# A change to a kernel

A Trainium2 kernel in raw Bass. Each change is traced through the code before it is run; then its result is given, and at the end why.

## The inputs

From the reference program:

~~~python
kernel_name = 'mk_vit_tower_postln_d1_tok_img768_r4_3446f7'
~~~

The reference program's inputs, by name, type and shape:

~~~text
x: float32 [64, 3, 128, 128]
L0_tok_patch_w: float32 [192, 3, 16, 16]
L0_tok_patch_b: float32 [192]
L0_tok_ln_g: float32 [192]
L0_tok_ln_b: float32 [192]
L0_tok_qkv_w: float32 [192, 576]
L0_tok_qkv_b: float32 [576]
L0_tok_proj_w: float32 [192, 192]
L0_tok_proj_b: float32 [192]
L0_tok_ff1_w: float32 [192, 768]
L0_tok_ff1_b: float32 [768]
L0_tok_ff2_w: float32 [768, 192]
L0_tok_ff2_b: float32 [192]
L0_attn_w_qkv: float32 [192, 576]
L0_attn_b_qkv: float32 [576]
L0_attn_w_proj: float32 [192, 192]
L0_attn_b_proj: float32 [192]
L0_ffn_Wg: float32 [3, 192]
L0_ffn_W1: float32 [3, 192, 768]
L0_ffn_b1: float32 [3, 768]
L0_ffn_W2: float32 [3, 768, 192]
L0_ffn_b2: float32 [3, 192]
~~~

## The kernel

This version passes the check below. Parts that the changes do not touch are left out, as marked.

~~~python
from contextlib import ExitStack
import numpy as np
import concourse.bass as bass
from concourse import mybir
F32 = mybir.dt.float32
F32R = mybir.dt.float32r
BF16 = mybir.dt.bfloat16
F16 = mybir.dt.float16
I32 = mybir.dt.int32
ACT = mybir.ActivationFunctionType
ALU = mybir.AluOpType
AX = mybir.AxisListType
P = 128
IMGS, TOK = 64, 64
D, FF, NH, DH = 192, 768, 12, 16
FA, FB = 128, 64
TILE = 512
NT = IMGS * TOK // TILE
# ... lines 19 to 48 left out
def product_fm(nc, out, w, cols, x, last=True):
    wah, wal, wbh, wbl = w
    xah, xal, xb = x
    nc.tensor.matmul(out, wah[:, cols], xah, start=True, stop=False)
    nc.tensor.matmul(out, wah[:, cols], xal, start=False, stop=False)
    nc.tensor.matmul(out, wal[:, cols], xah, start=False, stop=False)
    nc.tensor.matmul(out, wbh[:, cols], xb, start=False, stop=False)
    return nc.tensor.matmul(out, wbl[:, cols], xb, start=False, stop=last)
def product_tm(nc, out, x, w, cols, last=True):
    wah, wal, wbh, wbl = w
    xah, xal, xb = x
    nc.tensor.matmul(out, xah, wah[:, cols], start=True, stop=False)
    nc.tensor.matmul(out, xah, wal[:, cols], start=False, stop=False)
    nc.tensor.matmul(out, xal, wah[:, cols], start=False, stop=False)
    nc.tensor.matmul(out, xb, wbh[:, cols], start=False, stop=False)
    return nc.tensor.matmul(out, xb, wbl[:, cols], start=False, stop=last)
# ... lines 65 to 82 left out
def patch_stage(nc, stored, patches, w_patch, rows, ident_d, state_out):
    OWN = 4
    with ExitStack() as ctx:
# ... lines 86 to 95 left out
        half = m.sb("half", [P, BLK], F32)
# ... lines 97 to 99 left out
        ve = m.sb("ve", [P, BLK], F32)
        mark = m.sb("mark", [P, 1], F32)
        rstd = m.sb("rstd", [P, BLK], F32)
# ... lines 103 to 112 left out
        s_st, s_ag, s_ve, s_rs, s_z, s_x0, s_dup = (m.sem(n) for n in
            ("stats", "aggr", "var_eps", "rstd", "centered", "x0_ready", "x0_dup"))
        s_tr, s_oh, s_ol = m.sem("transposed"), m.sem("out_hi"), m.sem("out_lo")
        s_st_out = stored
        with nc.Block() as block:
# ... lines 118 to 137 left out
            def _(pool):
                nc.gpsimd.memset(half[:], -0.5).then_inc(s_half, 1)
                pool.wait_ge(s_half, 1)
                def split(t, u):
                    need(pool, s_emb, BLK * (t - 1))
                    for k, c in enumerate(range(OWN, PC, 2)):
                        pool.wait_ge(s_hi, PC // 2 * t + c // 2 + 1)
                        nc.gpsimd.tensor_tensor(xl[:, u, c:c + 2], raw[:, u, c:c + 2], xh[:, u, c:c + 2].bitcast(F32),
                                                ALU.subtract).then_inc(s_lo_pool, 1)
                def factor(t):
                    pool.wait_ge(s_ve, t + 1)
                    need(pool, s_x0, BLK * t)
                    nc.gpsimd.tensor_tensor(rstd[:], ve[:], half[:], ALU.pow).then_inc(s_rs, 1)
                def store(t, u):
                    pool.wait_ge(s_oh, 2 * t + 2)
                    pool.wait_ge(s_ol, 2 * t + 2)
# ... lines 154 to 167 left out
            def _(act):
# ... lines 169 to 173 left out
                def duplicate(t):
                    act.wait_ge(s_x0, BLK * t + BLK)
                    need(act, s_tr, 2 * t)
                    nc.scalar.copy(x0[:, :, P + FB:], x0[:, :, P:P + FB]).then_inc(s_dup, 1)
                def finish(t, u):
                    act.wait_ge(s_tr, 2 * t + 2)
                    need(act, s_st_out[u], 8 * (t - u))
                    nc.scalar.copy(out[:, u, 0], tr[:, 0]).then_inc(s_oh, 1)
                    nc.scalar.copy(out[:, u, 2], tr[:, 1]).then_inc(s_oh, 1)
# ... lines 183 to 194 left out
            def _(dve):
                def split(t, u):
                    need(dve, s_emb, BLK * (t - 1))
                    for k, c in enumerate(range(0, OWN, 2)):
                        dve.wait_ge(s_hi, 3 * t + k + 1)
                        nc.vector.tensor_tensor(xl[:, u, c:c + 2], raw[:, u, c:c + 2],
                                                xh[:, u, c:c + 2].bitcast(F32), ALU.subtract).then_inc(s_lo, 1)
                def normalize(t, u):
                    dve.wait_ge(s_emb, BLK * t + BLK)
                    nc.vector.tensor_tensor(y[:], emb[u][:, :, 0:D],
                                            cst[:, 0].unsqueeze(1).broadcast_to([P, BLK, D]), ALU.add).then_inc(s_y, 1)
# ... lines 206 to 214 left out
                    nc.vector.tensor_scalar(ve[:], mv[:, :, 1], EPS, None, ALU.add).then_inc(s_ve, 1)
                    for b in range(BLK):
                        nc.vector.scalar_tensor_tensor(out=z[:, b], in0=y[:, b], scalar=mv[:, b, 0:1], in1=cst[:, 1],
                                                       op0=ALU.subtract, op1=ALU.mult).then_inc(s_z, 1)
                    dve.wait_ge(s_rs, t + 1)
                    need(dve, s_tr, 2 * t)
                    for b in range(BLK):
                        dve.wait_ge(s_z, BLK * t + b + 1)
                        nc.vector.scalar_tensor_tensor(out=x0[:, b, 0:D], in0=z[:, b], scalar=rstd[:, b:b + 1],
                                                       in1=cst[:, 2], op0=ALU.mult, op1=ALU.add).then_inc(s_x0, 1)
                def finish(t, u):
                    dve.wait_ge(s_oh, 2 * t + 1)
                    nc.vector.tensor_tensor(out[:, u, 1], tr[:, 0], out[:, u, 0].bitcast(F32),
                                            ALU.subtract).then_inc(s_ol, 1)
                    dve.wait_ge(s_oh, 2 * t + 2)
                    low = out[FB:P, u, 2]
                    nc.vector.tensor_tensor(low, tr[FB:P, 1], low.bitcast(F32), ALU.subtract).then_inc(s_ol, 1)
# ... lines 232 to 240 left out
                nc.vector.tensor_tensor(wl[:], wraw[:], wh[:].bitcast(F32), ALU.subtract).then_inc(s_wl, 1)
                dve.wait_ge(s_const, 48)
                nc.vector.tensor_tensor(cst[:, 2], cst[:, 2], lnb[:], ALU.add).then_inc(s_pos, 1)
# ... lines 244 to 246 left out
            def _(pe):
# ... lines 248 to 264 left out
                def transpose(t, u):
                    pe.wait_ge(s_dup, t + 1)
                    need(pe, s_oh, 2 * t)
                    need(pe, s_ol, 2 * t)
# ... lines 269 to 278 left out
def ff_stage(nc, stored, name, state_in, state_out, w_ff, b_ff, ident_d, residual, operands=None, experts=None):
    LAG, HB = 3, 4
    RING = 6
    with ExitStack() as ctx:
# ... lines 283 to 300 left out
        s_oh, s_ol = m.sem("out_hi"), m.sem("out_lo")
# ... lines 302 to 320 left out
        def w1(f):
            a, b = slice(CH * f, CH * f + P), slice(CH * f + P, CH * f + 2 * P)
# ... lines 323 to 331 left out
        with nc.Block() as block:
# ... lines 333 to 384 left out
            def _(pool):
# ... lines 386 to 390 left out
                def store(t, u):
                    if with_piece(t):
# ... lines 393 to 395 left out
                        nc.gpsimd.tensor_tensor(el[:, 0:n], eraw[:, 0:n], eh[:, 0:n].bitcast(F32), ALU.subtract).then_inc(s_el, 1)
                    pool.wait_ge(s_oh, 2 * t + 2)
                    pool.wait_ge(s_ol, 2 * t + 2)
# ... lines 399 to 409 left out
            def _(act):
# ... lines 411 to 414 left out
                def finish(t, u):
                    act.wait_ge(s_ff2, NC * t + NC)
                    need(act, s_st[u], 8 * (t - u))
                    nc.scalar.activation(out[:, u, 0], acc[u][0][:], ACT.Identity, bias=bias[:, NC:NC + 1]).then_inc(s_oh, 1)
                    nc.scalar.activation(out[:, u, 2], acc[u][1][:], ACT.Identity, bias=bias[:, NC + 1:]).then_inc(s_oh, 1)
# ... lines 420 to 437 left out
            def _(dve):
                for f in range(NC):
                    dve.wait_ge(s_wh, f + 1)
                    nc.vector.tensor_tensor(chunk(wl, f), chunk(wraw, f), chunk(wh, f).bitcast(F32), ALU.subtract).then_inc(s_wl, 1)
# ... lines 442 to 444 left out
                def finish(t, u):
                    dve.wait_ge(s_oh, 2 * t + 1)
                    nc.vector.scalar_tensor_tensor(out=out[:, u, 1], in0=acc[u][0][:], scalar=bias[:, NC:NC + 1],
                                                   in1=out[:, u, 0].bitcast(F32), op0=ALU.add,
                                                   op1=ALU.subtract).then_inc(s_ol, 1)
                    dve.wait_ge(s_oh, 2 * t + 2)
                    low = out[FB:P, u, 2]
                    nc.vector.scalar_tensor_tensor(out=low, in0=acc[u][1][FB:P], scalar=bias[FB:P, NC + 1:],
                                                   in1=low.bitcast(F32), op0=ALU.add, op1=ALU.subtract).then_inc(s_ol, 1)
                def body(t, u):
                    if isinstance(t, int) and t == NT:
                        return finish(t - 1, 1 - u)
                    for f in range(NC):
# ... lines 458 to 462 left out
                        nc.vector.tensor_tensor(gl[:, n % RING], g[:, n % HB], gh[:, n % RING].bitcast(F32),
                                                ALU.subtract).then_inc(s_gl, 1)
# ... lines 465 to 468 left out
            def _(pe):
                def second(t, u, f):
                    n = NC * u + f
                    pe.wait_ge(s_gl, NC * t + f + 1)
                    if f == 0:
                        need(pe, s_ol, 2 * (t - 1))
                        need(pe, s_oh, 2 * (t - 1))
# ... lines 476 to 489 left out
                def body(t, u):
# ... lines 491 to 495 left out
                    for f in range(NC):
# ... lines 497 to 500 left out
                        product_fm(nc, hid[n % HB][:], w1(f), slice(0, P),
# ... lines 502 to 507 left out
def att_stage(nc, stored, s_kp, name, state_in, state_res, w_att, cols_d, ident_d, state_out=None, rows_d=None, sel_d=None,
              hidden=None, means=None, operands=None, preload=()):
    normed = state_out is None
    WP = D if normed else 2 * P
    WQ = 3 * P + D
    PLACED = [16 * 16, 16 * 4, 16 * 10]
    LASTS = NT * BLK
    with ExitStack() as ctx:
# ... lines 516 to 520 left out
        cols = m.sb("cols", [P, 7], F32)
        idf = m.sb("idf", [P, P], F32)
        idh = m.sb("idh", [P, P], F16)
        idr = m.sb("idr", [P, 2, D if normed else P], F32R)
        neg = m.sb("neg", [P, P], F32R)
        one = m.sb("one", [P, 1], BF16)
# ... lines 527 to 543 left out
        pp = m.ps("pp", [P, TILE])
# ... lines 545 to 547 left out
        s_one, s_pl, s_pre = m.sem("one"), m.sems("kq_placed", 3), m.sem("preloaded")
# ... lines 549 to 552 left out
        s_t, s_th, s_tl, s_pv, s_rc, s_nm = (m.sem(n) for n in
            ("e_transposed", "et_hi", "et_lo", "pv", "recip", "normed"))
        s_ot, s_oth, s_otl, s_pj = m.sem("o_transposed"), m.sem("ot_hi"), m.sem("ot_lo"), m.sem("projected")
        s_oh, s_ol = m.sem("out_hi"), m.sem("out_lo")
        s_st = stored
        if normed:
# ... lines 559 to 563 left out
            ve = m.sb("ve", [P, 1], F32)
            mark = m.sb("mark", [P, 1], F32)
            half = m.sb("half", [P, 1], F32)
            rstd = m.sb("rstd", [P, 1], F32)
            out = m.sb("out", [P, 2, D], F32)
            s_y, s_bs, s_ag, s_ve, s_rt, s_mm, s_half = (m.sem(n) for n in
                ("y", "stats", "aggr", "var_eps", "rstd", "mean", "half"))
# ... lines 571 to 581 left out
        idraw = m.sb("idraw", [P, 2 * (D if normed else P)], F32)[:]
# ... lines 583 to 590 left out
        def value_of(t, j):
            if j == 1 and not (isinstance(t, int) and not 1 <= t < NT):
                return t, 1
            if j == 3 and not (isinstance(t, int) and t >= NT - 1):
                return t + 1, 0
            return None
        def value_before(t, j):
            if j in (0, 2) and not (isinstance(t, int) and not 1 <= t < NT):
                return t, j // 2
            return None
        def project_of(t, u, j):
            if j == 3 and not (isinstance(t, int) and t >= NT - 2):
                return t + 2, u, 0
            if j < 2 and not (isinstance(t, int) and t >= NT - 1):
                return t + 1, 1 - u, j + 1
            return None
        def out_of(t, j):
            if normed or j not in (0, 3):
                return None
            if isinstance(t, int) and not (1 <= t <= NT if j == 3 else 2 <= t <= NT + 1):
                return None
            return 2 * (t - 1) if j == 3 else 2 * (t - 2) + 1
# ... lines 613 to 630 left out
        with nc.Block() as block:
            @block.sync
            def _(sp):
# ... lines 634 to 636 left out
                sp.dma_start(cols[:], cols_d).then_inc(s_c0, 16)
# ... lines 638 to 641 left out
                if normed:
# ... lines 643 to 647 left out
                def made(t, j):
                    n = 3 * t + j + 1
                    sp.wait_ge(s_qkl, n if isinstance(t, int) else sp.snap(n))
                def place_first(t, u):
                    read = BLK * (t - 1)
                    need(sp, s_sc, read if isinstance(t, int) else sp.snap(read))
                    made(t, 0)
                    place_k(sp, u, 0, 0, 0, s_pl[0])
                    place_k(sp, u, 0, 1, TOK, s_pl[0])
                def place_rest(t, u):
                    made(t, 1)
                    place_q(sp, u, 1, 0, 0, s_pl[1])
                    place_q(sp, u, 1, 1, TOK, s_pl[1])
                    if not at_start(t):
                        made(t, 2)
# ... lines 663 to 667 left out
                def load_res(t, u):
                    need(sp, s_pj, (t - 1) * (4 if normed else 2))
# ... lines 670 to 676 left out
                        place_rest(t + 1, 1 - u)
                    load_res(t, u)
                place_first(0, 0)
                place_rest(0, 0)
                body(0, 0)
                body(1, 1)
                with sp.Fori(0, 2) as i:
                    body(2 * i + 2, 0)
                    body(2 * i + 3, 1)
                body(6, 0)
                body(7, 1)
                if preload:
                    sp.wait_ge(s_pre, 16 * len(preload))
            @block.gpsimd
            def _(pool):
                nc.gpsimd.memset(one[:], 1.0).then_inc(s_one, 1)
                pool.wait_ge(s_one, 1)
                pool.wait_ge(s_qkl, 3)
                place_k(pool, 0, 2, 2, 0, s_kp)
                place_q(pool, 0, 2, 2, TOK, s_kp)
                if normed:
                    nc.gpsimd.memset(half[:], -0.5).then_inc(s_half, 1)
                    pool.wait_ge(s_half, 1)
                def second_rest(t, v):
                    pool.wait_ge(s_vb2, 2 * t + v + 1)
                    nc.gpsimd.tensor_tensor(vr[:, 1], vr[:, 0], vt[:, v, :, 1], ALU.subtract).then_inc(s_vr2, 1)
                def same(i):
                    ones = one[TOK * i:TOK * i + TOK].unsqueeze(2).unsqueeze(3).broadcast_to([TOK, 6, HP, DH])
                    return lambda dst, src: nc.gpsimd.tensor_tensor(dst, src, ones, ALU.mult)
                def place_own(n, t, u, v, i):
                    if i == 1 and n is not None:
                        need(pool, s_el, n + 1 if not (isinstance(n, int) and n >= LASTS) else LASTS)
                    if i == 1 and n is None:
                        pool.wait_ge(s_vr2, v + 1)
                    place_values(same(i), t, u, v, i, i, s_vpp)
                    if i == 1:
                        pool.wait_ge(s_vpp, 4 * t + 2 * v + 2)
# ... lines 714 to 733 stand in the diff
                        pool.dma_start(hidden[bass.ds((n - 4) * P, P), :], out[:, j % 2]).then_inc(s_st[j % 2], 16)
                    if j == 0 and out_of(t, j) is not None:
                        pool.wait_ge(s_oh, 2 * (t - 1))
                        pool.wait_ge(s_ol, 2 * (t - 1))
                        pool.dma_start(state_out[:, :, bass.ds((t - 2) * TILE, TILE)], out[:, 0].bitcast(F32)).then_inc(s_st[0], 16)
                for v in range(2):
                    second_rest(0, v)
                    await_values(pool, 0, v)
                    for i in range(2):
                        place_own(None, 0, 0, v, i)
                tiles(pool, lambda t, u: [slot(t, u, j) for j in range(BLK)], NT, 2)
                if not normed:
                    slot(NT + 1, (NT + 1) % 2, 0)
                if normed:
                    pool.wait_ge(s_st[0], 16 * LASTS // 2)
                    pool.wait_ge(s_st[1], 16 * LASTS // 2)
                else:
                    pool.wait_ge(s_st[0], 16 * NT)
            @block.scalar
            def _(act):
                for k in range(WCH):
                    act.wait_ge(s_w[k], 16)
                    nc.scalar.copy(part(wh, k), part(wraw, k)).then_inc(s_wh, 1)
                act.wait_ge(s_c0, 16)
                def project(t, u, j):
                    act.wait_ge(s_qk, 3 * t + j + 1)
                    need(act, s_pl[j], placed(t - 1, j))
                    if j == 2 and isinstance(t, int) and t == 1:
                        act.wait_ge(s_kp, PLACED[2])
                    nc.scalar.activation(ks[:, j, :, 0], projected(t, j)[:].rearrange("p (i n) -> p i n", i=2), ACT.Identity, bias=cols[:, j:j + 1]).then_inc(s_qkh, 1)
                def value_first(t, v):
                    k = 2 * t + v
                    src = pv[:, 0:2 * D].rearrange("p (b d) -> p b d", b=2)
                    act.wait_ge(s_v, k + 1)
                    need(act, s_vpa, 2 * (k - 1))
                    need(act, s_vpp, 2 * (k - 1))
                    nc.scalar.copy(vt[:, v, :, 0], src).then_inc(s_va, 1)
                def value_second(t, v):
                    act.wait_ge(s_vr, 2 * t + v + 1)
                    nc.scalar.copy(vt[:, v, :, 1], vr[:, 0]).then_inc(s_vb2, 1)
                def value_third(t, v):
                    act.wait_ge(s_vr2, 2 * t + v + 1)
                    nc.scalar.copy(vt[:, v, :, 2], vr[:, 1]).then_inc(s_vc, 1)
                def place_other(t, v, u):
                    await_values(act, t, v)
                    for i in range(2):
                        place_values(nc.scalar.copy, t, u, v, i, 1 - i, s_vpa)
                def slot(t, u, j):
                    n = BLK * t + j
                    made = out_of(t, j)
                    if made is not None:
                        act.wait_ge(s_pj, made + 1)
                        if j == 3:
                            need(act, s_st[0], 16 * (t - 1))
                        a = 0 if j == 3 else 1
                        nc.scalar.activation(out[:, 0, 2 * a], pp[:], ACT.Identity, bias=cols[:, 5 + a:6 + a]).then_inc(s_oh, 1)
                    if not (isinstance(n, int) and not 3 <= n < LASTS + 3):
                        act.wait_ge(s_ot, n - 2)
                        ou = u if j == 3 else 1 - u
                        at = slice(P * ((j + 1) % 4), P * ((j + 1) % 4) + P)
                        need(act, s_pj, (4 * (t - 1) if normed else 2 * (t - 1)) if not (isinstance(n, int) and n < 8) else 0)
                        nc.scalar.activation(ot[:, ou, 0, at], po[:, 0:P], ACT.Identity, bias=cols[:, 3:4]).then_inc(s_oth, 1)
# ... lines 796 to 805 stand in the diff
                        nc.scalar.activation(ee[:, j % 2], sc[:, 0:SC], ACT.Exp, scale=DH ** -0.5).then_inc(s_ex, 1)
                        act.wait_ge(s_ex, n + 1)
                        need(act, s_t, n - 1)
                        nc.scalar.copy(eh[:, j % 2], ee[:, j % 2]).then_inc(s_eh, 1)
                    if not (isinstance(n, int) and not 1 <= n < LASTS + 1):
# ... lines 811 to 816 stand in the diff
                        value_first(t + 1, 0)
                    if j == 0 and not (isinstance(t, int) and not 1 <= t < NT):
                        value_first(t, 1)
                for j in range(3):
                    project(0, 0, j)
                act.wait_ge(s_c, 64 if normed else 32)
                nc.scalar.copy(idr[:].rearrange("p a b -> p (a b)"), idraw).then_inc(s_id, 1)
                nc.scalar.copy(idh[:], idf[:]).then_inc(s_id, 1)
                nc.scalar.mul(neg[:], idf[:], -1.0).then_inc(s_id, 1)
                for v in range(2):
                    value_first(0, v)
                    value_second(0, v)
                    value_third(0, v)
                    place_other(0, v, 0)
                project(1, 1, 0)
                tiles(act, lambda t, u: [slot(t, u, j) for j in range(BLK)], NT, 2)
                if not normed:
                    slot(NT + 1, (NT + 1) % 2, 0)
            @block.vector
            def _(dve):
                for k in range(WCH):
                    dve.wait_ge(s_wh, k + 1)
                    nc.vector.tensor_tensor(part(wl, k), part(wraw, k), part(wh, k).bitcast(F32), ALU.subtract).then_inc(s_wl, 1)
                def project(t, u, j):
                    dve.wait_ge(s_qkh, 3 * t + j + 1)
                    need(dve, s_pl[j], placed(t - 1, j))
                    if j == 2 and isinstance(t, int) and t == 1:
                        dve.wait_ge(s_kp, PLACED[2])
                    nc.vector.scalar_tensor_tensor(out=ks[:, j, :, 1], in0=projected(t, j)[:].rearrange("p (i n) -> p i n", i=2),
                                                   scalar=cols[:, j:j + 1], in1=ks[:, j, :, 0].bitcast(F32), op0=ALU.add,
                                                   op1=ALU.subtract).then_inc(s_qkl, 1)
                def rest(t, v):
                    k = 2 * t + v
                    src = pv[:, 0:2 * D].rearrange("p (b d) -> p b d", b=2)
                    dve.wait_ge(s_va, k + 1)
                    need(dve, s_vr2, k)
                    nc.vector.tensor_tensor(vr[:, 0], src, vt[:, v, :, 0], ALU.subtract).then_inc(s_vr, 1)
                def slot(t, u, j):
                    n = BLK * t + j
                    with_norm = normed and not (isinstance(n, int) and not 4 <= n < LASTS + 4)
                    c = n - 3
                    if with_norm:
                        need(dve, s_oh, c - 1)
                        dve.wait_ge(s_pj, c)
                        nc.vector.tensor_tensor(y[:], pp[:, 0:D], rows[:], ALU.add).then_inc(s_y, 1)
                        dve.wait_ge(s_y, c)
                        nc.vector.bn_stats(st[:], y[:]).then_inc(s_bs, 1)
                        dve.wait_ge(s_bs, c)
                        nc.vector.memset(mark[:], 0.0)
# ... lines 866 to 879 stand in the diff
                        nc.vector.tensor_reduce(mx[:], s3, AX.X, ALU.max).then_inc(s_mx, 1)
                    if not (isinstance(n, int) and not 3 <= n < LASTS + 3):
                        dve.wait_ge(s_oth, 2 * (n - 2))
                        ou = u if j == 3 else 1 - u
                        at = slice(P * ((j + 1) % 4), P * ((j + 1) % 4) + P)
                        nc.vector.scalar_tensor_tensor(out=ot[:, ou, 1, at], in0=po[:, 0:P], scalar=cols[:, 3:4],
                                                       in1=ot[:, ou, 0, at].bitcast(F32), op0=ALU.add,
                                                       op1=ALU.subtract).then_inc(s_otl, 1)
# ... lines 888 to 907 stand in the diff
                        sums = po[:, 0:HP * 2 * VW].rearrange("p (h i w) -> p h i w", h=HP, i=2)[:, :, 0, 2 * DH:]
                        nc.vector.reciprocal(rs[:].rearrange("p (h c) -> p h c", c=2), sums).then_inc(s_rc, 1)
                        dve.wait_ge(s_rc, n - 1)
                        for i in range(2):
                            r = slice(TOK * i, TOK * i + TOK)
                            pr = po[r, 0:HP * 2 * VW].rearrange("p (h i w) -> p h i w", h=HP, i=2)[:, :, i]
                            nc.vector.tensor_tensor(o[r, 0:D].rearrange("p (h c d) -> p h c d", h=HP, c=2),
                                                    pr[:, :, 0:2 * DH].rearrange("p h (c d) -> p h c d", c=2),
                                                    rs[r].rearrange("p (h c) -> p h c", c=2).unsqueeze(3).broadcast_to([TOK, HP, 2, DH]),
                                                    ALU.mult).then_inc(s_nm, 1)
                dve.wait_ge(s_c0, 16)
                for j in range(3):
                    project(0, 0, j)
                for v in range(2):
                    rest(0, v)
                project(1, 1, 0)
                dve.wait_ge(s_c, 64 if normed else 32)
                tiles(dve, lambda t, u: [slot(t, u, j) for j in range(BLK)], NT, 2)
                if not normed:
                    slot(NT + 1, (NT + 1) % 2, 0)
                if normed:
                    dve.wait_ge(s_mm, LASTS)
                    nc.vector.tensor_copy(means[:, 0:IMGS], sc[:, SC:SC + IMGS]).then_inc(s_me, 1)
                    nc.vector.tensor_copy(means[0:FB, IMGS:2 * IMGS], sc[0:FB, SC + IMGS:SC + 2 * IMGS]).then_inc(s_me, 1)
            @block.tensor
            def _(pe):
                def project(t, u, j):
                    xs = (x[:, u, 0], x[:, u, 1], x[:, u, 2])
                    if j == 0:
                        need(pe, s_x[u], 8 * (t - u) + 16)
                    first = isinstance(t, int) and t == 0
                    need(pe, s_qkl, j - 1 if first else 3 * t + j)
                    to = projected(t, j)[:].rearrange("p (i s n) -> p i s n", i=2, n=TOK)
                    product_fm(nc, to, WK, slice(P * j, P * j + P), tuple(by_image(k) for k in xs)).then_inc(s_qk, 1)
                def values(t, u, v):
                    need(pe, s_vr, 2 * t + v)
                    for b in range(2):
                        at = P * (2 * v + b)
                        rows_ = tuple(x[:, u, k, at:at + P] for k in range(3))
                        last = product_tm(nc, pv[:, D * b:D * b + D], rows_, WV, slice(0, D))
                    last.then_inc(s_v, 1)
# ... lines 949 to 953 left out
                        if at_start(t):
                            pe.wait_ge(s_kp, PLACED[2])
                    need(pe, s_ex, n)
                    for g in range(3):
                        o_ = sc[:, 4 * TOK * g:4 * TOK * g + 4 * TOK]
                        qh, ql = (q[:, u, g, k, P * j:P * j + P] for k in range(2))
                        kh, kl = (kb[:, u, g, :, k, TOK * j:TOK * j + TOK] for k in range(2))
                        nc.tensor.matmul(o_, qh, kh, start=g != 1, stop=False, skip_group_check=True)
                        nc.tensor.matmul(o_, qh, kl, start=False, stop=False, skip_group_check=True)
                        last = nc.tensor.matmul(o_, ql, kh, start=False, stop=True, skip_group_check=True)
                    last.then_inc(s_sc, 1)
                def less_max(n):
                    pe.wait_ge(s_mx, n + 1)
                    for h, k in ((0, HA), (HA, NH)):
                        last = nc.tensor.matmul(sc[:, TOK * h:TOK * k], neg[:], mx[:, h:k].unsqueeze(2).broadcast_to([P, k - h, TOK]),
                                                start=False, stop=True, skip_group_check=True)
                    last.then_inc(s_sub, 1)
                def image_means(n, j):
                    need(pe, s_ex, n if not (isinstance(n, int) and n > LASTS) else LASTS)
                    pe.wait_ge(s_oh, n - 4)
                    src = out[:, (j - 1) % 2]
                    c = SC + 2 * (n - 5)
                    nc.tensor.matmul(sc[:, bass.ds(c, 2)], src[:, 0:P], sel[:], start=True, stop=True)
                    nc.tensor.matmul(sc[0:FB, bass.ds(c + IMGS, 2)], src[:, P:D], sel[:], start=True,
                                     stop=True).then_inc(s_mm, 1)
                def slot(t, u, j):
                    n = BLK * t + j
                    if normed and not (isinstance(n, int) and n < 5):
                        image_means(n, j)
                    if not (isinstance(t, int) and t >= NT):
                        scores(t, u, j)
                    if not (isinstance(n, int) and not 3 <= n < LASTS + 3):
                        pe.wait_ge(s_nm, 2 * (n - 2))
                        nc.tensor.transpose(po[:, 0:P], o[:, 0:FA], idf[:])
                        last = nc.tensor.transpose(po[0:FB, P:2 * P], o[:, FA:D], idf[:])
                        last.then_inc(s_ot, 1)
                    if project_of(t, u, j):
# ... lines 991 to 1000 stand in the diff
                        need(pe, s_tl, n - 1)
                        for e, src in ((0, eh), (1, el)):
# ... lines 1003 to 1008 stand in the diff
                        pe.wait_ge(s_tl, n - 1)
                        need(pe, s_otl, 2 * (n - 2))
                        if jj == 0 or jj == 2:
                            tt = (t if j >= 2 else t - 1)
                            pe.wait_ge(s_vpp, 4 * tt + 2 * (jj // 2) + 2)
                            pe.wait_ge(s_vpa, 4 * tt + 2 * (jj // 2) + 2)
                        for hp in range(HP):
                            o_ = po[:, 2 * VW * hp:2 * VW * hp + 2 * VW].rearrange("p (i w) -> p i w", i=2)
                            terms = [(0, 0), (0, 1), (0, 2), (1, 0), (1, 1)]
                            for k, (e, v) in enumerate(terms):
                                last = nc.tensor.matmul(o_, et[:, j % 2, e, P * hp:P * hp + P], vb[:, uu, :, 3 * jj + v, hp],
                                                        start=k == 0, stop=k == len(terms) - 1)
                        last.then_inc(s_pv, 1)
                    if not normed and j >= 2 and not at_start(t):
                        a, uu = j - 2, 1 - u
                        pe.wait_ge(s_otl, 2 * BLK * t)
                        need(pe, s_ol, 2 * (t - 1) + a)
                        if a == 0:
                            need(pe, s_res[uu], 8 * (t - 1 - uu) + 16)
                        product_fm(nc, pp[:], WO, slice(P * a, P * a + P), (ot[:, uu, 0], ot[:, uu, 1], ot[:, uu, 2]), last=False)
                        if a == 0:
                            nc.tensor.matmul(pp[:], idr[:, 0], res[:, uu, 0], start=False, stop=False)
                            nc.tensor.matmul(pp[:], idr[:, 0], res[:, uu, 1], start=False, stop=True).then_inc(s_pj, 1)
                        else:
                            nc.tensor.matmul(pp[:], idr[:, 1], res[:, uu, 2], start=False, stop=True).then_inc(s_pj, 1)
                    if normed:
                        if not (isinstance(n, int) and not 3 <= n < LASTS + 3):
                            uu, at = (u if j == 3 else 1 - u), slice(P * ((j + 1) % 4), P * ((j + 1) % 4) + P)
                            pe.wait_ge(s_otl, 2 * (n - 2))
                            need(pe, s_y, n - 3)
                            if j == 3:
                                need(pe, s_res[uu], 8 * (t - uu) + 16)
                            product_tm(nc, pp[:, 0:D], tuple(ot[:, uu, k, at] for k in range(3)), WO, slice(0, D), last=False)
                            nc.tensor.matmul(pp[:, 0:D], res[:, uu, 0, at], idr[:, 0], start=False, stop=False)
                            nc.tensor.matmul(pp[:, 0:D], res[:, uu, 1, at], idr[:, 0], start=False, stop=False)
                            nc.tensor.matmul(pp[:, 0:D], res[:, uu, 2, at], idr[:, 1], start=False, stop=True).then_inc(s_pj, 1)
                for j in range(3):
                    pe.wait_ge(s_wl, 1 if j == 0 else 2)
                    project(0, 0, j)
                pe.wait_ge(s_wl, WCH)
                for v in range(2):
                    values(0, 0, v)
                project(1, 1, 0)
                pe.wait_ge(s_id, 3)
                tiles(pe, lambda t, u: [slot(t, u, j) for j in range(BLK)], NT, 2)
                if normed:
                    image_means(LASTS + 4, 0)
def route_stage(nc, means, wg, C, hidden, lists, weights):
    with ExitStack() as ctx:
# ... lines 1058 to 1069 left out
        before, image = C[0:IMGS, 0:IMGS], C[0:IMGS, IMGS:IMGS + 1]
# ... lines 1071 to 1073 left out
        with nc.Block() as block:
# ... lines 1075 to 1084 left out
            def _(dve):
# ... lines 1086 to 1095 left out
                step(v.tensor_scalar(e3[:, 0], ps[0:IMGS, 0:NE], s1[:, 0:1], None, ALU.subtract))
                dve.wait_ge(s_e, 1)
                step(v.tensor_reduce(s1[:, 1:2], e3[:, 1], AX.X, ALU.add))
# ... lines 1099 to 1102 left out
                step(v.tensor_scalar(e3[:, 4], e3[:, 3], -1.0, 1.0, ALU.mult, ALU.add))
# ... lines 1104 to 1111 left out
                step(v.tensor_reduce(cnt[:, 1], gt[:], AX.X, ALU.add))
                step(v.memset(cnt[:, 2], 0.0))
                step(v.tensor_copy(cnt[:, 2, 1:2], cnt[:, 1, 0:1]))
                step(v.tensor_tensor(cnt[:, 2, 2:3], cnt[:, 1, 0:1], cnt[:, 1, 1:2], ALU.add))
                step(v.scalar_tensor_tensor(out=e3[:, 6], in0=cnt[0:IMGS, 2], scalar=float(GRP), in1=ps[0:IMGS, 2 * P:2 * P + NE],
                                            op0=ALU.mult, op1=ALU.add))
                step(v.tensor_tensor(e3[:, 7], e3[:, 6], onehot, ALU.mult))
                step(v.tensor_reduce(s1[:, 5:6], e3[:, 7], AX.X, ALU.add))
# ... lines 1120 to 1122 left out
                step(v.tensor_scalar(row[:, 0], pr[0:1, P:P + SLOTS], -1.0, 1.0, ALU.mult, ALU.add))
                step(v.scalar_tensor_tensor(out=row[:, 1], in0=row[:, 0], scalar=float(IMGS), in1=pr[0:1, 0:SLOTS],
                                            op0=ALU.mult, op1=ALU.add))
                step(v.tensor_tensor(row[:, 2], row[:, 0], slots[0:1], ALU.mult))
                step(v.tensor_tensor(row[:, 3], row[:, 1], row[:, 2], ALU.add))
# ... lines 1128 to 1130 left out
                step(v.scalar_tensor_tensor(out=lists[:, 2 * SLOTS:], in0=slots[0:1, 0:NB], scalar=cnt[0:1, 2, 2:3],
                                            in1=row[:, 0, 0:NB], op0=ALU.is_ge, op1=ALU.add))
                for i in range(2):
                    r = slice(TOK * i, TOK * i + TOK)
                    step(v.tensor_copy(weights[r], pr[r, 2 * P:2 * P + SLOTS].rearrange("p (k c) -> p k c", c=2)[:, :, i]))
            @block.tensor
            def _(pe):
                nc.tensor.matmul(ps[0:IMGS, 0:NE], means[:, 0:IMGS], wg[:, 0], start=True, stop=False)
                nc.tensor.matmul(ps[0:IMGS, 0:NE], means[0:FB, IMGS:2 * IMGS], wg[0:FB, 1], start=False, stop=True).then_inc(s_p, 1)
# ... lines 1140 to 1146 left out
def moe_stage(nc, stored, hidden, lists, weights, first, second, ident_d, out_d):
    UN = 4
    HB, RING = 2, 2 * NC
    with ExitStack() as ctx:
# ... lines 1151 to 1165 left out
        ve = m.sb("ve", [P, BLK], F32)
        half = m.sb("half", [P, BLK], F32)
        mark = m.sb("mark", [P, 1], F32)
        rstd = m.sb("rstd", [P, BLK], F32)
# ... lines 1170 to 1173 left out
        s_id, s_half, s_end = m.sem("ident"), m.sem("half"), m.sem("last_rows_stored")
# ... lines 1175 to 1179 left out
        s_wc, s_ya, s_yb, s_bs, s_ag, s_ve, s_rt, s_o = (m.sem(n) for n in
            ("weight", "biased", "added", "stats", "aggr", "var_eps", "rstd", "out_ready"))
# ... lines 1182 to 1208 left out
        with nc.Block() as block:
# ... lines 1210 to 1239 left out
            def _(pool):
                nc.gpsimd.memset(half[:], -0.5).then_inc(s_half, 1)
                pool.wait_ge(s_half, 1)
                def body(b, r):
# ... lines 1244 to 1246 left out
                    pool.wait_ge(s_ve, p + 1)
                    nc.gpsimd.tensor_tensor(rstd[:], ve[:], half[:], ALU.pow).then_inc(s_rt, 1)
# ... lines 1249 to 1292 left out
            def _(dve):
                def ready(b, r):
                    u = r % 2
                    dve.wait_ge(s_xh, 2 * b + 1)
                    nc.vector.tensor_tensor(xs[:, u, 1], tr[:, 0], xs[:, u, 0].bitcast(F32), ALU.subtract).then_inc(s_xl, 1)
                    dve.wait_ge(s_xh, 2 * b + 2)
                    low = xs[FB:P, u, 2]
                    nc.vector.tensor_tensor(low, tr[FB:P, 1], low.bitcast(F32), ALU.subtract).then_inc(s_xl, 1)
                def finish(b, r):
# ... lines 1302 to 1304 left out
                    for j in range(BLK):
# ... lines 1306 to 1308 left out
                        nc.vector.tensor_tensor(yc[:], acc[j][:, D:2 * D], w2[:, u, 2 * NC * D:].bitcast(F32), ALU.add).then_inc(s_yc, 1)
                        dve.wait_ge(s_yc, c)
                        nc.vector.tensor_tensor(ya[:], acc[j][:, 0:D], yc[:], ALU.add).then_inc(s_ya, 1)
                        dve.wait_ge(s_ya, c + BLK)
                        nc.vector.scalar_tensor_tensor(out=yb[:, j], in0=ya[:], scalar=wc[:, j:j + 1], in1=xt[:, r, j, 0:D],
                                                       op0=ALU.mult, op1=ALU.add).then_inc(s_yb, 1)
# ... lines 1315 to 1320 left out
                    nc.vector.tensor_scalar(ve[:], mv[:, :, 1], EPS, None, ALU.add).then_inc(s_ve, 1)
                    dve.wait_ge(s_rt, b + 1)
                    need(dve, s_st[u], 8 * GRP * (b - u))
                    for j in range(BLK):
                        nc.vector.tensor_scalar(out[:, u, j], yb[:, j], mv[:, j, 0:1], rstd[:, j:j + 1], ALU.subtract,
                                                ALU.mult).then_inc(s_o, 1)
                def body(b, r):
                    u = r % 2
                    if not ended(b):
                        for f in range(NC):
# ... lines 1331 to 1335 left out
                            nc.vector.tensor_tensor(gl[:, n], g[:, n % 4], gh[:, n].bitcast(F32), ALU.subtract).then_inc(s_gl, 1)
# ... lines 1337 to 1345 left out
            def _(pe):
# ... lines 1347 to 1354 left out
                def second_product(b, r):
# ... lines 1356 to 1358 left out
                    for j in range(BLK):
                        need(pe, s_ya, BLK * b + j + 1)
                        o = acc[j][:, 0:2 * D].rearrange("p (k d) -> p k d", k=2)
                        at = slice(P * j, P * j + P)
# ... lines 1363 to 1369 left out
                def body(b, r):
                    u = r % 2
                    if not ended(b):
                        need(pe, s_w1[u], 8 * (b - u) + 16)
                        pe.wait_ge(s_xl, 2 * b + 2)
                        for f in range(NC):
                            n = NC * u + f
                            need(pe, s_g, NC * b + f + 1 - HB)
                            product_fm(nc, hid[n % HB][:], W1(u), slice(P * f, P * f + P),
# ... lines 1379 to 1397 left out
def lay_out(**a):
# ... lines 1399 to 1407 left out
    out["ident"] = np.concatenate([eye, np.tile(np.eye(FB, dtype=np.float32), (2, 2))], 1)
# ... lines 1409 to 1413 left out
    def att(wq, bq, wp, bp, normed):
# ... lines 1415 to 1417 left out
        wp = stacked(wp if normed else doubled(wp))
# ... lines 1419 to 1425 left out
    tm[:, 1, P:] = np.tile(np.eye(FB, dtype=np.float32), (2, 1))
# ... lines 1427 to 1488 left out
~~~

## The check

Each version is built for the chip and then run in the instruction-level simulator with its race detector on. The run must end, and the outputs must be finite and agree with the reference within bounds. A version can fail by a data race, a semaphore race, a deadlock, NaN or inf, wrong values, a read of memory that it has not written, or a refusal by the build. The simulator fills memory that was never written with NaN and refuses most reads of bytes that still belong to an earlier tile. The race detector takes semaphore waits and drains, with what follows from them, as order. Queue order serves between TensorE's matmuls and transposes, except in the row-tile case below; on another engine it does not order a compute instruction's write after an earlier compute instruction's read, whatever the distance. It also counts as data races, when nothing orders them, two engines on one PSUM bank and 32-partition quadrant, reads included; two matmuls from different row tiles of one tiling mode into one bank and quadrant; and two Pool instructions in which different Q7 cores both read or both write the same 16 partitions, the cores being counted from each operand's start partition. A wait on an engine's compute instruction covers its earlier compute instructions. Most reads of SBUF or PSUM bytes last written under another tensor's name are refused, padding included.

## Change 1, to the kernel above

~~~diff
--- before.py
+++ after.py
@@ -714,20 +714,22 @@
                 def slot(t, u, j):
                     n = BLK * t + j
                     with_norm = normed and not (isinstance(n, int) and not 4 <= n < LASTS + 4)
-                    if with_norm:
-                        pool.wait_ge(s_ve, n - 3)
-                        nc.gpsimd.tensor_tensor(rstd[:], ve[:], half[:], ALU.pow).then_inc(s_rt, 1)
                     if value_before(t, j):
                         await_values(pool, *value_before(t, j))
                     if not (isinstance(t, int) and t >= NT):
                         pool.wait_ge(s_eh, n + 1)
                         need(pool, s_t, n - 1)
                         nc.gpsimd.tensor_tensor(el[:, j % 2], ee[:, j % 2], eh[:, j % 2], ALU.subtract).then_inc(s_el, 1)
+                    if normed and not (isinstance(n, int) and not 3 <= n < LASTS + 3):
+                        pool.wait_ge(s_ve, n - 2)
+                        nc.gpsimd.tensor_tensor(rstd[:], ve[:], half[:], ALU.pow).then_inc(s_rt, 1)
                     if value_of(t, j):
                         second_rest(*value_of(t, j))
                     if value_before(t, j):
                         tv, v = value_before(t, j)
                         for i in range(2):
+                            if i == 1 and normed and not (isinstance(n, int) and n < 4):
+                                pool.wait_ge(s_rt, n - 2)
                             place_own(n, tv, u, v, i)
                     if with_norm:
                         pool.wait_ge(s_oh, n - 3)
@@ -796,10 +798,6 @@
                         nc.scalar.activation(ot[0:FB, ou, 2, at], po[0:FB, P:2 * P], ACT.Identity, bias=cols[0:FB, 4:5]).then_inc(s_oth, 1)
                     if project_of(t, u, j):
                         project(*project_of(t, u, j))
-                    if value_of(t, j):
-                        value_second(*value_of(t, j))
-                    if value_before(t, j):
-                        value_third(*value_before(t, j))
                     if not (isinstance(t, int) and t >= NT):
                         act.wait_ge(s_sub, n + 1)
                         need(act, s_el, n - 1)
@@ -811,6 +809,10 @@
                         act.wait_ge(s_t, n)
                         need(act, s_pv, n - 2)
                         nc.scalar.copy(et[:, (j + 1) % 2, 1], pt[:, 1, 0:SC]).then_inc(s_tl, 1)
+                    if value_of(t, j):
+                        value_second(*value_of(t, j))
+                    if value_before(t, j):
+                        value_third(*value_before(t, j))
                     if value_before(t, j):
                         place_other(*value_before(t, j), u)
                     if j == 2 and not (isinstance(t, int) and t >= NT - 1):
@@ -866,14 +868,6 @@
                         nc.vector.bn_aggr(mv[:], st[:]).then_inc(s_ag, 1)
                         dve.wait_ge(s_ag, c)
                         nc.vector.tensor_scalar(ve[:], mv[:, 1:2], EPS, None, ALU.add).then_inc(s_ve, 1)
-                    made = out_of(t, j)
-                    if made is not None:
-                        a = 0 if j == 3 else 1
-                        dve.wait_ge(s_oh, made + 1)
-                        r, c = (slice(FB, P), 2) if a else (slice(0, P), 1)
-                        nc.vector.scalar_tensor_tensor(out=out[r, 0, c], in0=pp[r], scalar=cols[r, 5 + a:6 + a],
-                                                       in1=out[r, 0, 2 * a].bitcast(F32), op0=ALU.add,
-                                                       op1=ALU.subtract).then_inc(s_ol, 1)
                     if not (isinstance(t, int) and t >= NT):
                         dve.wait_ge(s_sc, n + 1)
                         s3 = sc[:, 0:SC].rearrange("p (h k) -> p h k", h=NH)
@@ -888,20 +882,28 @@
                         nc.vector.scalar_tensor_tensor(out=ot[FB:P, ou, 2, at], in0=po[0:FB, P:2 * P], scalar=cols[0:FB, 4:5],
                                                        in1=ot[0:FB, ou, 2, at].bitcast(F32), op0=ALU.add,
                                                        op1=ALU.subtract).then_inc(s_otl, 1)
-                    if value_of(t, j):
-                        rest(*value_of(t, j))
+                    made = out_of(t, j)
+                    if made is not None:
+                        a = 0 if j == 3 else 1
+                        dve.wait_ge(s_oh, made + 1)
+                        r, k = (slice(FB, P), 2) if a else (slice(0, P), 1)
+                        nc.vector.scalar_tensor_tensor(out=out[r, 0, k], in0=pp[r], scalar=cols[r, 5 + a:6 + a],
+                                                       in1=out[r, 0, 2 * a].bitcast(F32), op0=ALU.add,
+                                                       op1=ALU.subtract).then_inc(s_ol, 1)
                     if with_norm:
                         dve.wait_ge(s_rt, c)
                         need(dve, s_mm, c - 1)
                         need(dve, s_st[j % 2], 8 * (n - 4 - j % 2))
                         nc.vector.tensor_scalar(out[:, j % 2], y[:], mv[:, 0:1], rstd[:], ALU.subtract,
                                                 ALU.mult).then_inc(s_oh, 1)
+                    if project_of(t, u, j):
+                        project(*project_of(t, u, j))
                     if not (isinstance(n, int) and not 1 <= n < LASTS + 1):
                         dve.wait_ge(s_t, n)
                         need(dve, s_pv, n - 2)
                         nc.vector.tensor_copy(et[:, (j + 1) % 2, 0], pt[:, 0, 0:SC]).then_inc(s_th, 1)
-                    if project_of(t, u, j):
-                        project(*project_of(t, u, j))
+                    if value_of(t, j):
+                        rest(*value_of(t, j))
                     if not (isinstance(n, int) and not 2 <= n < LASTS + 2):
                         dve.wait_ge(s_pv, n - 1)
                         need(dve, s_ot, n - 2)
@@ -991,10 +993,6 @@
                         project(*project_of(t, u, j))
                     if j == 2 and not (isinstance(t, int) and t >= NT - 1):
                         values(t + 1, 1 - u, 0)
-                    if not (isinstance(t, int) and t >= NT):
-                        less_max(n)
-                    if j == 0 and not (isinstance(t, int) and not 1 <= t < NT):
-                        values(t, u, 1)
                     if not (isinstance(n, int) and not 1 <= n < LASTS + 1):
                         pe.wait_ge(s_el, n)
                         need(pe, s_th, n - 1)
@@ -1003,6 +1001,10 @@
                             for hp in range(HP):
                                 last = nc.tensor.transpose(pt[:, e, P * hp:P * hp + P], src[:, (j + 1) % 2, P * hp:P * hp + P], idh[:])
                         last.then_inc(s_t, 1)
+                    if not (isinstance(t, int) and t >= NT):
+                        less_max(n)
+                    if j == 0 and not (isinstance(t, int) and not 1 <= t < NT):
+                        values(t, u, 1)
                     if not (isinstance(n, int) and not 2 <= n < LASTS + 2):
                         jj, uu = (j - 2) % 4, u if j >= 2 else 1 - u
                         pe.wait_ge(s_th, n - 1)
~~~

### Trace

1. The diff, in order:
- Pool `slot`: `factor` (`rstd`, `s_rt`) moves behind `el`, and one slot earlier: range 3..LASTS+2, waiting on `s_ve` n-2. A wait on `s_rt` is added before `place_own` with i=1.
- Activation: `value_second`/`value_third` (`vt`, `s_vb2`, `s_vc`) move behind the exp and `et` copies.
- Vector, first two hunks: the non-normed `out` low part (`pp`, `s_ol`) moves behind `mx` and `otl`, and a local is renamed from `c` to `k`.
- Vector, later: `project` moves before the `et` copy and `rest` (`pv`, `vr`) after it.
- Tensor: the `pt` transposes move before `less_max` (`sc`) and `values(t, u, 1)`.

2. Factor counts. LASTS = 32. The old range 4..35 waited for n-3; the new range 3..34 waits for n-2. Both give 1..32, so 32 increments. Vector's c = n-3 at slots 4..35 also takes 1..32. At n=8, Pool waits `s_ve` 6, made at Vector slot 9.

3. Can that look-ahead close a cycle? Vector slot 9 starts with `wait_ge(s_pj, 6)`, made at the end of PE slot 8. PE slot 8 needs `s_el` 8 (Pool slot 7), `s_mx` 9 (Vector slot 8), `s_tl`/`s_th` 7 (slot 8), `s_otl` 12 and `s_vpp` 8 (Pool slot 6). None lies behind Pool's slot-8 factor; `el` of slot 8 is before it. Vector slot 8 waits `s_rt` 5, from Pool slot 7. At n=3, `s_ve` 1 needs `s_pj` 1 from PE slot 3. At n=34 it needs Vector slot 35, where c=32. No cycle appears.

4. Does the early factor overwrite `rstd` too soon? Vector reads value n-3 in slot n and increments `s_ve` to n-2 only in slot n+1. A wait on that increment covers the earlier read. Vector rewrites `ve` only after `dve.wait_ge(s_rt, c)` of the previous slot, so `ve` is safe too.

5. Q7 cores. The factor starts at partition 0 and `place_own` i=1 at partition 64, so different cores touch the upper half. The `s_el` n+1 wait no longer covers the factor, which follows `el`. The added `pool.wait_ge(s_rt, n - 2)` does: at n=4 it is 2, after the factors of slots 3 and 4. `value_before` requires t≥1, so no normed slot skips it. After i=1, the `s_vpp` wait protects the next full-width instruction. The check's text demands such an order between the two.

6. Values chain. Pool's `await_values` stands before `el` n, while the third piece now follows Activation's exp n and `et`. Activation's exp needs only `s_el` n-1; the `et` copy needs `s_t` n, whose PE transpose takes `s_el` n from Pool slot n-1. The third piece at (t,0) waits `s_vr2` 2t+1 from Pool slot (t-1,3), whose factor needs Vector slot (t,0)'s beginning, not its end. The second piece at (t,1) waits `s_vr` 2t+2 from Vector's late `rest`, which needs `s_vr2` 2t+1 and `s_va` 2t+2, both earlier. No loop.

7. `vr` reuse: `rest` waits `s_vr2` k, and `second_rest` follows `s_vb2`, so both readers of `vr[:, 0]` are covered. For `vr[:, 1]`, `value_third` (t,0) precedes `value_second` (t,1) on Activation, so `s_vb2` covers that read.

8. PE order. Transposes n-1 wait `s_el` n and `s_th`/`s_tl` n-1, all from slot n-1. `less_max` then accumulates into `sc`. Do transposes clear its bits? The PSUM page confines clearing to the written bank; `pt` and `sc` are named separately, with the `pt` allocation left out. `values(t, u, 1)` needs `s_vr` 2t+1 from slot (t-1,3).

9. Non-normed `pp`: at (t,3), Activation waits `s_pj` 2t-1, then Vector waits `s_oh` 2t-1 and reads. PE's next write in that slot waits `s_ol` 2t-1. Vector reaches it after `mx` and `otl`, whose PE producers precede that write. At (t,0), the second half raises `s_ol` to 2t-2, which PE needs at (t,2). Bank reads and writes stay ordered.

10. Renaming to `k` leaves `c` intact for `with_norm`. Vector's `project` waits on `s_qkh` from Activation's project, before exp; neither `project` needs the current `et` copy. The `et` overwrites retain `s_pv` n-2.

11. No fault follows from the printed lines. The riskiest access is `place_own` i=1 after the moved factor, closed by the `s_rt` wait. Hidden `await_values`, `place_values` and PSUM allocation leave some doubt. The forecast is a pass.

Verdict before the run: it passes the check (chance of passing: 85 in 100).

### Result

The version passed the check. It also gave the right result on a Trainium2 chip.

## Why change 1 passed

A near version failed with a data race:

~~~text
RaceCondition: Serialization hazard (Pool instruction with Q7 core 4 reading SBUF partitions 64-79 then Pool instruction with Q7 core 0 reading SBUF partitions 64-79): the earlier instruction is Pool instruction #181 and engine Pool is only synchronized with Pool instructions through #180 when the current instruction issues; two Q7 cores both reading, or both writing, the same 16 SBUF partitions at the same time can corrupt data and hang the Pool engine (seen on trn2 hardware). Make the Pool engine wait for the earlier instruction's completion before it issues the current one.
Earlier instruction:
[cut]
~~~

From that version to this one:

~~~diff
--- before.py
+++ after.py
@@ -729,4 +729,6 @@
                         tv, v = value_before(t, j)
                         for i in range(2):
+                            if i == 1 and normed and not (isinstance(n, int) and n < 4):
+                                pool.wait_ge(s_rt, n - 2)
                             place_own(n, tv, u, v, i)
                     if with_norm:
~~~

The riskiest move puts `rstd` (`ALU.pow`) behind `el` on Pool. It starts at partition 0 and spans 128 partitions, so Q7 core 4 serves 64-79. `place_own` with i=1 slices operands from `TOK * i` = 64, so core 0 serves those partitions. The rule, stated in the check and the message, is that Pool must wait for the first to complete.

Inside `place_own`, the `s_el` wait to n+1 reaches `el` only, and the moved pow comes after it. Before the change the pow preceded `el`, so that wait covered it.

`pool.wait_ge(s_rt, n - 2)` closes the gap. Factors run from slot 3, so slot n leaves `s_rt` at n-2: 2 at n=4, 28 at n=30. `value_before` needs t≥1, so the guard `n < 4` skips no such placement.

The near version lacks only this wait. Its message reports core 4, then core 0, on partitions 64-79, with Pool synchronized through #180 and not #181. The pair is likely `el` as #180 and the pow as #181, with `place_own` i=1 as the later instruction; the message as printed names no operands. The near version on a chip: not run. The passing version was also right on a chip.

The trace in hindsight. The forecast was right. Step 5 decided it: it found that `s_el` no longer covers the pow and that `s_rt` does.
Step 3, "`s_tl`/`s_th` 7 (slot 8)": value 7 is made in slot 7, as step 8's count implies.
Step 3, "starts with `wait_ge(s_pj, 6)`": `need(dve, s_oh, c - 1)`, here 5, comes first; Vector slot 8 supplies it.
Step 6, "exp needs only `s_el` n-1": `act.wait_ge(s_sub, n + 1)` precedes it.
None of these creates a cycle.
Step 8 rested on the left-out `pt` allocation, and steps 5 and 6 on the left-out `place_values` and `await_values`. The pass settles those doubts for the check.

To carry over. When a full-width Pool instruction moves past another whose completion wait guarded a later Pool instruction starting at partition 64, check that a wait or drain before the later one still covers the moved instruction, a wait by that instruction's own increment or by that of a Pool compute instruction after it.
